# A change to a kernel

A Trainium2 kernel in raw Bass. Each change is traced through the code before it is run; then its result is given, and at the end why.

## The inputs

From the reference program:

~~~python
kernel_name = 'mk_gnn_preln_d1_gnn_r64_b75b6d'
_drawn_inputs = setup_inputs
def setup_inputs(seed: int=0):
    np.random.seed(seed)
    _w = jnp.asarray
    def _rec_inputs():
        import jax
        import jax.numpy as jnp
        _gk = jax.random.key(seed)
        x = -0.000202 + 1 * jax.random.normal(jax.random.fold_in(_gk, 1), (100000, 128), jnp.float32)
        src = jax.random.randint(jax.random.fold_in(_gk, 2), (50000,), 0, 100000, jnp.int32)
        dst = jax.random.randint(jax.random.fold_in(_gk, 3), (50000,), 0, 100000, jnp.int32)
        _o = jnp.argsort(dst, stable=True)
        src = src[_o]
        dst = dst[_o]
        edge_type_4 = jax.random.randint(jax.random.fold_in(_gk, 12), (50000,), 0, 4, jnp.int32)
        return (x, src, dst, edge_type_4)
    x, src, dst, edge_type_4 = _rec_inputs()
    def _L0_gnn_setup():
        import jax, jax.numpy as jnp
        import numpy as np
        N_NODES = 50000
        N_EDGES = 10000
        HIDDEN = 128
        EDGE_TYPES = 4
        key = jax.random.key(seed)
        ks = jax.random.split(key, 12)
        H, T = (HIDDEN, EDGE_TYPES)
        s1 = 1.0 / np.sqrt(2 * H)
        s2 = 1.0 / np.sqrt(H)
        return {'x': jax.random.normal(ks[0], (N_NODES, H), dtype=jnp.float32), 'edge_index': jax.random.randint(ks[1], (2, N_EDGES), 0, N_NODES, dtype=jnp.int64), 'edge_type': jax.random.randint(ks[2], (N_EDGES,), 0, T, dtype=jnp.int64), 'W1': jax.random.uniform(ks[3], (T, 2 * H, H), jnp.float32, -s1, s1), 'b1': jax.random.uniform(ks[4], (T, H), jnp.float32, -s1, s1), 'W2': jax.random.uniform(ks[5], (T, H, H), jnp.float32, -s2, s2), 'b2': jax.random.uniform(ks[6], (T, H), jnp.float32, -s2, s2), 'W_ih': jax.random.uniform(ks[7], (3 * H, H), jnp.float32, -s2, s2), 'W_hh': jax.random.uniform(ks[8], (3 * H, H), jnp.float32, -s2, s2), 'b_ih': jax.random.uniform(ks[9], (3 * H,), jnp.float32, -s2, s2), 'b_hh': jax.random.uniform(ks[10], (3 * H,), jnp.float32, -s2, s2)}
    _L0_gnn_all = _L0_gnn_setup()
    _L0_gnn_in = {k: v for k, v in _L0_gnn_all.items() if k in ('W1', 'b1', 'W2', 'b2', 'W_ih', 'W_hh', 'b_ih', 'b_hh')}
    del _L0_gnn_all
    return {'x': x, 'src': src, 'dst': dst, 'edge_type_4': edge_type_4, 'L0_gnn_W1': _L0_gnn_in['W1'], 'L0_gnn_b1': _L0_gnn_in['b1'], 'L0_gnn_W2': _L0_gnn_in['W2'], 'L0_gnn_b2': _L0_gnn_in['b2'], 'L0_gnn_W_ih': _L0_gnn_in['W_ih'], 'L0_gnn_W_hh': _L0_gnn_in['W_hh'], 'L0_gnn_b_ih': _L0_gnn_in['b_ih'], 'L0_gnn_b_hh': _L0_gnn_in['b_hh']}
def setup_inputs(seed=0):
    import zlib
    import numpy as np
    out = dict(_drawn_inputs(seed))
    spreads = {}
    factors = {'L0_gnn_b1': 27.024, 'L0_gnn_b2': 6.062, 'L0_gnn_b_hh': 4.909, 'L0_gnn_b_ih': 2.683}
    for name, (base, spread) in spreads.items():
        noise = np.random.default_rng([zlib.crc32(name.encode()), seed]).standard_normal(out[name].shape)
        drawn = base * np.exp(spread * noise) if base else spread * noise
        out[name] = jnp.asarray(drawn.astype(out[name].dtype))
    for name, factor in factors.items():
        out[name] = (out[name] * factor).astype(out[name].dtype)
    return out
~~~

## The kernel

This version passes the check below. Parts that the changes do not touch are left out, as marked.

~~~python
from contextlib import ExitStack
import concourse.bass as bass
from concourse import mybir
F32 = mybir.dt.float32
F32R = mybir.dt.float32r
I32 = mybir.dt.int32
ALU = mybir.AluOpType
ACT = mybir.ActivationFunctionType
AX_X = mybir.AxisListType.X
P = 128
D = 128
TYPES = 4
TILES = 4
GROUP = TILES * P
HALF = GROUP // 2
WIN = 64
EPS = 1e-5
RSQRT_SEED = 0x5F3759DF
CAP_TILES = 102
CAP = CAP_TILES * P
# ... lines 21 to 24 left out
UNROLL = 8
# ... lines 26 to 29 left out
PIECES = (32, 16, 8)
FIRST_PIECES = (26, 13)
LONGEST = PIECES[0]
# ... lines 33 to 35 left out
PICK_OPS = 22
# ... lines 37 to 43 left out
def pieces_of(k):
    return FIRST_PIECES if k == 0 else PIECES
# ... lines 46 to 63 left out
def gnn_layer(nc, x, edge_rows, dst_cols, dst_flat, types, W1, b1, W2, b2, WihT, WhhT, b_ih, b_hh, out):
    NODES = x.shape[0]
    NG = groups_of(NODES)
    EG = edge_rows.shape[1]
    ECOLS = EG * TILES
    EROWS = ECOLS * P
    SEGMENTS = -(-ECOLS // P)
    BOUNDS = 2 * NG
    BP = BOUNDS // 4
# ... lines 73 to 77 left out
    DENSE = TYPES * CAP
# ... lines 79 to 84 left out
    with ctx:
        def sb(name, shape, dt=F32):
            return ctx.enter_context(nc.sbuf_tensor(name, shape, dt))
        def sem(name):
            return ctx.enter_context(nc.semaphore(name))
        iota_i = sb("iota_i", [P, HALF], I32)
        iota = sb("iota", [P, HALF])
        part_i = sb("part_i", [P, 1], I32)
        part = sb("part", [P, 1])
        ident = sb("ident", [P, P])
# ... lines 95 to 113 left out
        row_is = sb("row_is", [P, 2])
        records = sb("records", [P, ECOLS, 2], I32)
        dst_i = sb("dst_i", [P, ECOLS], I32)
# ... lines 117 to 123 stand in the diff
        rank_i = sb("rank_i", [P, 4], I32)
        ranked = sb("ranked", [P, 4, TYPES + 1])
        count = sb("count", [P, 4, TYPES])
        starts_f = sb("starts_f", [P, 4, TYPES])
        starts_i = sb("starts_i", [P, 16], I32)
        starts_two = sb("starts_two", [BP, 2, 16], I32)
        starts = sb("starts_row", [1, 4 * BOUNDS], I32)
        limit_i = sb("limit_i", [P, 16], I32)
# ... lines 132 to 135 left out
        general = sb("general", [1, 1], I32)
# ... lines 137 to 175 left out
        type_rows = borrow(n_t[:], 0, GROUP).bitcast(I32).rearrange("p (k c) -> p k c", k=TILES)
        type_rows_f = borrow(n_t[:], GROUP, GROUP).rearrange("p (k c) -> p k c", k=TILES)
        edge_cols = borrow(n_n[:], 0, 2 * ECOLS).bitcast(I32).rearrange("p (g k) -> p g k", k=2 * TILES)
# ... lines 179 to 185 left out
        found_f = n_n[:].rearrange("p r w -> p (r w)").rearrange("p (b k c) -> p b k c", b=4, k=2)
        smaller = borrow(n_zc[:], 0, 4 * P).rearrange("p (b c) -> p b c", b=4)
        mine = borrow(n_zc[:], 4 * P, 4 * P).rearrange("p (b c) -> p b c", b=4)
# ... lines 189 to 193 left out
        ends = n_d[:].rearrange("p r w -> p (r w)").bitcast(I32).rearrange("p (k e c) -> p k e c", k=SEGMENTS, e=2)
        keys = borrow(n_out[:], 0, 2 * SEGMENTS * P).bitcast(I32).rearrange("p (k s c) -> p k s c", k=SEGMENTS, s=2)
        masks = n_sel[:].rearrange("p r k w -> p (r k w)").rearrange("p (k t c) -> p k t c", k=SEGMENTS, t=TYPES)
        pick_in = borrow(n_h[:], 0, 2 * P).rearrange("p (s c) -> p s c", s=2)
        tops, heights = (borrow(n_h[:], at * P, 2 * LONGEST).rearrange("p (s n) -> p s n", s=2) for at in (2, 3))
        forward, levels = (borrow(n_h[:], at * P, 2 * LONGEST).bitcast(I32).rearrange("p (s n) -> p s n", s=2)
                           for at in (4, 5))
        key_rise = borrow(n_h[:], 6 * P, P)
        key_level = borrow(n_h[:], 7 * P, P).bitcast(I32)
        early = e_msg[:].rearrange("p r t w -> p (r t w)")[:, UNROLL // 2 * 520:].bitcast(F32)
        picks_0 = early[:, 0:4 * P].bitcast(I32).rearrange("p (t s w) -> p t s w", t=TYPES, s=2)
        real, kind_rows = early[:, 6 * P:7 * P], early[:, 7 * P:8 * P]
# ... lines 206 to 211 stand in the diff
        list_base_i = spare_i[:, SEGMENTS * ROW_COLS:SEGMENTS * ROW_COLS + TYPES]
        list_base = spare[:, SEGMENTS * ROW_COLS:SEGMENTS * ROW_COLS + TYPES]
        first_row = rows_work[:, 0:TYPES]
        over = rows_work[:, TYPES:TYPES + len(PIECES) * TYPES].rearrange("p (z t) -> p z t", z=len(PIECES))
# ... lines 216 to 226 stand in the diff
        g_r = borrow(n_e[:], 0, 4 * D).rearrange("p (k d) -> p k d", k=4)
        g_msg = borrow(n_e[:], 4 * D, D)
        g_spread = borrow(n_e[:], 5 * D, D)
# ... lines 230 to 235 left out
        g_idx = sb("g_idx", [P, 3], I32)
# ... lines 237 to 245 left out
        bank = [ctx.enter_context(nc.psum_tensor(f"bank{b}", [P, GROUP], F32)) for b in range(8)]
        BT, BA, BRZ, BHN, BIN, BE0, BE1 = (0, 1), 2, 3, 4, 5, 6, 7
        hidden_part = slice(0, 2 * P)
        message_part = slice(2 * P, 4 * P)
# ... lines 250 to 255 stand in the diff
        s_split = sem("s_split")
        s_prep = sem("s_prep")
        s_passed = sem("s_passed")
# ... lines 259 to 261 left out
        s_src = sem("s_src")
        s_src_turned = sem("s_src_turned")
        s_counted = sem("s_counted")
        s_based = sem("s_based")
        s_rowed = sem("s_rowed")
        s_pick = sem("s_pick")
# ... lines 268 to 310 left out
        l_listed = [[sem(f"l_listed{k}_{pair_}") for pair_ in range(2)] for k in range(SEGMENTS)]
# ... lines 312 to 355 left out
        NODE_TILES = NG * TILES
# ... lines 357 to 359 left out
        CHECK_STEP = 14
        block = ctx.enter_context(nc.Block())
        TAIL = NODES - (NG - 1) * GROUP
        parts = [(k, min(P, TAIL - k * P)) for k in range(TILES) if TAIL > k * P]
        def unit_rows(table, q, pair_):
            two = table[2 * pair_ * CAP:2 * (pair_ + 1) * CAP, :].rearrange("(t c) w -> c t w", t=2)
# ... lines 366 to 379 stand in the diff
                load_segment(k)
            sp.dma_start(dst_i[:], dst_cols).then_inc(s_dst, 16)
            sp.dma_start(ends_types[:, 0, :], dst_flat[0:EROWS].rearrange("(c p) -> c p", p=P)).then_inc(s_table, 16)
            sp.dma_start(ends_types[:, 1, :], types[0, :].rearrange("(c p) -> c p", p=P)).then_inc(s_table, 16)
            sp.wait_ge(s_spread, 1)
            sp.dma_start(lists[0:TYPES * CAP, :].rearrange("(p c) k -> p (c k)", p=P), spread_rows).then_inc(s_padded, 16)
# ... lines 386 to 392 left out
            sp.dma_start(b2_two[:], b2.rearrange("(a t) o -> a (t o)", a=1).to_broadcast([P, TYPES * D])
                         ).then_inc(s_weights, 16)
            def load_rows(q, m):
# ... lines 396 to 402 stand in the diff
            for n in range(2):
                sp.dma_start(pairs[:, n, :], dst_flat[n:n + EROWS].rearrange("(p c) -> p c", p=P)
                             ).then_inc(s_pairs, 16)
            def starts_and_general(i):
# ... lines 407 to 413 left out
                    sp.dma_start(starts[:], starts_dram[0:4 * BOUNDS].rearrange("(a n) -> a n", a=1)
                                 ).then_inc(s_starts, 16)
                if i == GENERAL_STEP:
# ... lines 417 to 424 stand in the diff
                            sp.dma_start(node_sums[bass.ds(n * P, P), :], g_zero).then_inc(g_cleared, 16)
                        sp.dma_start(node_sums[NG * GROUP:NG * GROUP + P, :], g_zero).then_inc(g_cleared, 16)
                        sp.wait_ge(g_scattered, 16 * ECOLS)
# ... lines 428 to 436 left out
            def step(i, m):
# ... lines 438 to 445 left out
                if isinstance(i, int) and i == LIST_HEAD - 1:
                    for k in range(segment_of(q) + 1, SEGMENTS):
                        for pair_ in range(2):
                            wait_listed(k, pair_)
# ... lines 450 to 479 left out
        def _(pool):
# ... lines 481 to 503 left out
            def wait_half(h):
                job, side = h // 2, h % 2
                pool.wait_ge(s_pick, PICK_OPS * (job + 1))
                pool.wait_ge(s_rowed, 1 if job < TYPES else SEGMENTS)
# ... lines 508 to 551 left out
            def relative_tags(g, m):
# ... lines 553 to 560 left out
                G.tensor_tensor(n_rel[:, s % 2, :].rearrange("p (h k) -> p h k", h=2),
                                n_win[:, s, :, TAG].bitcast(F32).rearrange("p (h k) -> p h k", h=2),
                                base[:, bass.ds(2 * g, 2)].unsqueeze(2).to_broadcast([P, 2, 2]), ALU.add).then_inc(n_reled, 1)
            def half_of(i):
# ... lines 565 to 571 stand in the diff
                    pool.wait_ge(l_loaded[m % UNROLL], uses(i, m % UNROLL, UNROLL, 16))
                    if due(i - 7):
                        pool.wait_ge(e_normed, i - 7)
# ... lines 575 to 598 left out
        def _(dve):
            V = nc.vector
            chain = [0]
            def link(ins):
                chain[0] += 1
# ... lines 604 to 609 stand in the diff
                V.memset(turn_mask[:], 0)
                V.memset(odd[:], 0.0)
                V.memset(bn[:], 0.0)
                V.memset(ones128[:], 1.0)
                dve.wait_ge(s_iota, 1)
                link(V.tensor_copy(part[:], part_i[:]))
                link(V.tensor_copy(iota[:], iota_i[:]))
                V.tensor_scalar(above_r[:], iota[:, 0:P], part[:], None, ALU.is_gt)
                V.tensor_copy(ones_r[:], ones128[:])
                V.tensor_scalar(value_mask[:], part_i[:], 0.0, float((1 << VALUE_BITS) - 1), ALU.mult, ALU.add)
                V.tensor_scalar(level_mask[:], part_i[:], 0.0, float(SPAN << VALUE_BITS), ALU.mult, ALU.add)
                V.tensor_copy(spare_rows, spare_rows_i)
                V.tensor_copy(list_base, list_base_i)
                link(V.tensor_scalar(ident[:], iota[:, 0:P], part[:], None, ALU.is_equal))
# ... lines 624 to 642 stand in the diff
                link(V.tensor_copy(last_f[rows, k:k + 1], ends[rows, k, 1, P - 1:P]))
                V.tensor_scalar(far_end[rows, k:k + 1], first_f[rows, k:k + 1], float(SPAN), None, ALU.add)
                link(V.tensor_scalar(key_top[rows, k:k + 1], first_f[rows, k:k + 1],
                                     float(SPAN + (KEY_ONE >> VALUE_BITS)), float(1 << VALUE_BITS), ALU.add, ALU.mult))
                link(V.tensor_scalar(key_rise[rows, :], ends[rows, k, 1, :], -float(1 << VALUE_BITS), key_top[rows, k:k + 1],
# ... lines 648 to 655 stand in the diff
            def row_segment(k):
                rows = slice(0, seg_rows[k])
                n = seg_rows[k]
                dve.wait_ge(s_based, k + 1)
                link(V.scalar_tensor_tensor(out=found_here[rows, :], in0=bank[2][rows, k * TYPES:(k + 1) * TYPES],
                                            scalar=float(max(P * (k * P // TILES - MARGIN), 0)),
                                            in1=counted[rows, k, 0:TYPES], op0=ALU.is_ge, op1=ALU.mult))
                V.tensor_tensor(first_row[rows, :], bank[2][rows, k * TYPES:(k + 1) * TYPES], list_base[rows, :], ALU.add)
                for z, size in enumerate(pieces_of(k)):
                    ins = V.tensor_scalar(over[rows, z, :], found_here[rows, :], float(size), None, ALU.is_ge)
                link(ins)
                for z, size in enumerate(pieces_of(k)):
                    V.scalar_tensor_tensor(out=chosen[rows, z, :], in0=found_here[rows, :], scalar=float(2 * size),
                                           in1=over[rows, z, :], op0=ALU.is_le if z == 0 else ALU.is_lt, op1=ALU.mult)
                    V.scalar_tensor_tensor(out=target[rows, z, 1, :], in0=found_here[rows, :], scalar=-float(size),
                                           in1=first_row[rows, :], op0=ALU.add, op1=ALU.add)
# ... lines 672 to 682 stand in the diff
                out = (picks_0[rows, t] if k == 0 else picks[rows, job - TYPES]).rearrange("p s (n e) -> p s n e", e=2)
                def after(n):
                    dve.wait_ge(s_pick, PICK_OPS * job + n)
                V.tensor_tensor(pick_in[rows], keys[rows, k].bitcast(F32),
                                masks[rows, k, t, :].bitcast(F32).unsqueeze(1).to_broadcast([seg_rows[k], 2, P]), ALU.mult
                                ).then_inc(s_pick, 1)
                after(1)
                for n in range(LONGEST // 8):
                    cols = slice(8 * n, 8 * n + 8)
                    for side in range(2):
                        if n:
                            after(4 * n - 2 + side)
                            V.match_replace(out=pick_in[rows, side, :], in_to_replace=tops[rows, side, 8 * n - 8:8 * n],
                                            in_values=pick_in[rows, side, :], imm_value=0.0).then_inc(s_pick, 1)
                    for side in range(2):
                        if n:
                            after(4 * n + side)
                        V.max(out=tops[rows, side, cols], in_=pick_in[rows, side, :]).then_inc(s_pick, 1)
                after(15)
                V.tensor_tensor(forward[rows], tops[rows].bitcast(I32),
                                turn_mask[rows].unsqueeze(2).to_broadcast([seg_rows[k], 2, LONGEST]), ALU.bitwise_xor
                                ).then_inc(s_pick, 1)
                after(16)
                V.tensor_tensor(levels[rows], forward[rows],
                                level_mask[rows].unsqueeze(2).to_broadcast([seg_rows[k], 2, LONGEST]), ALU.bitwise_and
                                ).then_inc(s_pick, 1)
                for side in range(2):
                    turned = forward[rows, side, ::-1] if side else forward[rows, side, :]
                    V.tensor_tensor(out[:, side, :, 0], turned, value_mask[rows].to_broadcast([seg_rows[k], LONGEST]),
                                    ALU.bitwise_and).then_inc(s_pick, 1)
                after(17)
                V.tensor_scalar(heights[rows], levels[rows], -1.0 / (1 << VALUE_BITS), far_end[rows, k:k + 1], ALU.mult, ALU.add
                                ).then_inc(s_pick, 1)
                after(20)
# ... lines 717 to 733 stand in the diff
                V.tensor_copy(type_cols, bank[0][:, 0:ECOLS]).then_inc(g_type_rows, 1)
                dve.wait_ge(g_type_rows, 2)
                for t in range(TYPES):
                    V.tensor_scalar(place, type_cols, float(t), None, ALU.is_equal).then_inc(g_type_rows, 1)
                    dve.wait_ge(g_type_rows, 3 + 2 * t)
                    V.scalar_tensor_tensor(out=is_type[:, t, :], in0=dst_f[:], scalar=float(NODES), in1=place,
                                           op0=ALU.is_lt, op1=ALU.mult).then_inc(g_type_rows, 1)
                    dve.wait_ge(g_type_rows, 4 + 2 * t)
            def prepare_weights():
                dve.wait_ge(s_weights, 16 * N_WEIGHTS)
                dve.wait_ge(s_split, N_SPLITS)
                V.tensor_tensor(whh_lo[:], whh[:], whh_hi[:].bitcast(F32), ALU.subtract)
                V.tensor_tensor(wih_lo[:], wih[:], wih_hi[:].bitcast(F32), ALU.subtract)
# ... lines 747 to 750 left out
                V.scalar_tensor_tensor(out=b2_rows[:], in0=b2_lo[:].bitcast(F32), scalar=row_is[:, 1:2],
                                       in1=b2_parts[:], op0=ALU.mult, op1=ALU.add).then_inc(s_edges_ready, 1)
                link(V.tensor_tensor(bsum[:], bih[:], bhh[:], ALU.add))
                V.tensor_scalar(bneg[:], bsum[:], -1.0, None, ALU.mult).then_inc(s_gates_ready, 1)
                V.tensor_scalar(base[:], base_i[:], -1.0, None, ALU.mult).then_inc(s_bases, 1)
            def rank_bounds():
                V.tensor_copy(bound[:], bound_i[:])
                link(V.tensor_copy(bound_line, bound_line_i))
                for k in range(SEGMENTS):
                    rows = slice(0, seg_rows[k])
                    ins = V.tensor_scalar(passed[rows, k, :], bound_line[rows, :], last_f[rows, k:k + 1], None, ALU.is_gt)
                ins.then_inc(s_passed, 1)
            def take_ranks():
                dve.wait_ge(s_ranked, 1)
                link(V.tensor_copy(ranked[:], bank[3][:, 0:4 * (TYPES + 1)].rearrange("p (b t) -> p b t", b=4)))
                V.tensor_scalar(rank_i[:], ranked[:, :, TYPES], float(ECOLS - 1), None, ALU.min).then_inc(s_rank_i, 1)
            def list_totals():
                link(V.tensor_copy(listed[:], bank[3][:, 64:64 + SEGMENTS * TYPES].rearrange("p (k t) -> p k t", k=SEGMENTS)))
                for k in range(1, SEGMENTS):
# ... lines 770 to 783 stand in the diff
                link(V.tensor_tensor(descends, pairs[:, 0, :], pairs[:, 1, :], ALU.is_gt))
                V.tensor_reduce(odd[:, 0:1], descends, AX_X, ALU.add)
                list_totals()
                sizes = sized[:].rearrange("p (k t) -> p k t", k=SEGMENTS)
                for k in range(SEGMENTS - 1):
                    link(V.tensor_scalar(short[:, k, :], listed[:, SEGMENTS - 1, :],
                                         float(P * ((k + 1) * P // TILES - MARGIN)), None, ALU.min))
                link(V.tensor_tensor(short[:], listed[:, 0:SEGMENTS - 1, :], short[:], ALU.is_lt))
                V.tensor_reduce(odd[:, 1:2], short[:].rearrange("p k t -> p (k t)"), AX_X, ALU.add)
                V.tensor_scalar(sizes[:, 0, :], counted[:, 0, 0:TYPES], float(2 * FIRST_PIECES[0]), None, ALU.is_gt)
                link(V.tensor_scalar(sizes[:, 1:, :], counted[:, 1:, 0:TYPES], float(2 * LONGEST), None, ALU.is_gt))
                link(V.tensor_reduce(odd[:, 5:6], sized[:], AX_X, ALU.add))
                V.scalar_tensor_tensor(out=sizes[:, 0, :], in0=counted[:, 0, 0:TYPES], scalar=float(FIRST_PIECES[-1]),
# ... lines 797 to 814 left out
                for t in range(TYPES):
                    ins = V.scalar_tensor_tensor(out=late[0:BP, :, t], in0=limits[0:BP, :, t], scalar=float(t * CAP),
# ... lines 817 to 819 left out
                V.tensor_reduce(odd_sum[:], odd[:], AX_X, ALU.add).then_inc(s_odd, 1)
                dve.wait_ge(s_odd_summed, 1)
                V.tensor_scalar(general[:], bank[BT[0]][0:1, 0:1], 0.5, None, ALU.is_gt).then_inc(s_general, 1)
            def general_sums():
                dve.wait_ge(s_general, 1)
                with dve.If(dve.value_load(general[:], min_val=0, max_val=1) > 0):
                    type_edges()
                    V.memset(g_zero, 0.0).then_inc(g_blank, 1)
                    with dve.Fori(0, ECOLS) as c:
# ... lines 829 to 832 left out
                        V.tensor_copy(g_idx[:, 2:3], dst_i[:, bass.ds(c, 1)]).then_inc(g_indexed, 1)
# ... lines 834 to 838 left out
                        V.tensor_scalar(g_spread, ones128[:], g_dst[:], None, ALU.mult).then_inc(g_spreaded, 1)
# ... lines 840 to 844 left out
                        V.scalar_tensor_tensor(out=g_shift[:], in0=g_mv[:, :, 0], scalar=-1.0, in1=g_rstd[:],
                                               op0=ALU.mult, op1=ALU.mult).then_inc(g_ops, 1)
# ... lines 847 to 855 left out
                        for t in range(TYPES):
                            ins = V.tensor_scalar(g_r[:, t, :], bank[1][:, t * D:(t + 1) * D], b1_cols[:, t:t + 1], 0.0,
                                                  ALU.add, ALU.max)
                        ins.then_inc(g_relued, 1)
                        dve.wait_ge(g_messaged, 4 * c + 1)
                        V.tensor_scalar(g_msg, bank[2][:, 0:D], g_types[:, 0:1], None, ALU.mult).then_inc(g_messaged, 1)
                        for t in range(1, TYPES):
                            dve.wait_ge(g_messaged, 4 * c + 1 + t)
                            ins = V.scalar_tensor_tensor(out=g_msg, in0=bank[2][:, t * D:(t + 1) * D],
                                                         scalar=g_types[:, t:t + 1], in1=g_msg,
                                                         op0=ALU.mult, op1=ALU.add)
                            if t < TYPES - 1:
                                ins.then_inc(g_messaged, 1)
                            else:
                                ins.then_inc(g_ops, 1)
                        dve.wait_ge(g_across, c + 1)
                        V.tensor_scalar(g_same, bank[3][:, 0:D], g_dst[:], None, ALU.is_equal).then_inc(g_samed, 1)
# ... lines 873 to 875 left out
                    V.tensor_copy(g_tag[:], part[:]).then_inc(g_blank, 1)
                    dve.wait_ge(g_blank, 2)
                    with dve.Fori(0, NODE_TILES) as n:
# ... lines 879 to 882 left out
                        V.tensor_scalar(g_tag[:], g_tag[:], float(P), None, ALU.add).then_inc(g_blank, 1)
                        dve.wait_ge(g_blank, 2 * n + 4)
                        V.tensor_tensor(g_row_out[:, D:2 * D].bitcast(F32R), g_row_in, g_row_out[:, 0:D],
                                        ALU.subtract).then_inc(g_split, 1)
                    dve.wait_ge(s_starts, 16)
                    windows = starts[:].rearrange("p (b t) -> p b t", t=TYPES)
                    for t in range(TYPES):
                        ins = V.tensor_scalar(windows[:, :, t], base_i[0:1, :], DENSE + t * WIN, None, ALU.add)
                    ins.then_inc(g_starts, 1)
# ... lines 892 to 900 left out
            def node_stats(g, m, batch_m):
                s, r, slot = m % UNROLL, batch_m % 4, batch_m % UNROLL // 4
                tail = isinstance(g, int) and g == NG - 1
                dve.wait_ge(n_loaded[s], uses(g, s, UNROLL, 16) + (16 * (len(parts) - 1) if tail else 0))
# ... lines 905 to 908 left out
            def newton(first, n, slot):
                dve.wait_ge(ln_ops, first * (LN_ROOTS // 4) + n + 1)
                old, new = ((root, root2), (root2, root), (root, rstd[:, slot, :]))[n // 4]
                if n % 4 == 0:
                    ins = V.tensor_tensor(root_t[:], old[:], old[:], ALU.mult)
                elif n % 4 == 1:
                    ins = V.tensor_tensor(root_u[:], root_t[:], half_var[:], ALU.mult)
                elif n % 4 == 2:
                    ins = V.tensor_scalar(root_t[:], root_u[:], -1.0, 1.5, ALU.mult, ALU.add)
                elif n < 11:
                    ins = V.tensor_tensor(new[:], root_t[:], old[:], ALU.mult)
                else:
# ... lines 921 to 924 left out
                    V.tensor_tensor(new, root_t[:], old[:], ALU.mult).then_inc(ln_rooted, 4)
                    return
                ins.then_inc(ln_ops, 1)
            def ln_part(i, m, place):
# ... lines 929 to 939 left out
                elif (third, place) == (0, 7):
                    dve.wait_ge(ln_vared, first + 4)
                    V.tensor_scalar(root[:].bitcast(I32), half_var[:].bitcast(I32), -0.5, float(RSQRT_SEED - (1 << 22)),
                                    ALU.mult, ALU.add).then_inc(ln_ops, 1)
# ... lines 944 to 949 left out
                elif (third, place) == (2, 3):
                    dve.wait_ge(ln_rooted, first + 4)
                    V.scalar_tensor_tensor(out=shift[:, slot, :], in0=bn[:, slot, :, 1], scalar=-1.0, in1=rstd[:, slot, :],
                                           op0=ALU.mult, op1=ALU.mult).then_inc(ln_shifted, 4)
            def low_half(i, m):
                q, s = i - 10, (m - 10) % UNROLL
                if within(q, UNITS):
                    dve.wait_ge(e_high, q + 1)
                    V.tensor_tensor(e_msg[:, s, :, D:2 * D],
                                    bank[BE1][:, message_part].rearrange("p (t d) -> p t d", t=2),
                                    e_msg[:, s, :, 0:D].bitcast(F32), ALU.subtract).then_inc(e_low, 1)
            def step(i, m):
                g, s = i - LAG - 2, (m - LAG - 2) % 4
                if within(g, NG):
# ... lines 964 to 966 left out
                    V.tensor_tensor(n_out[:, s, :], n_xh[:, s, :], bank[BHN][:], ALU.subtract).then_inc(n_outed, 1)
# ... lines 968 to 972 left out
                if within(g, NG):
# ... lines 974 to 976 left out
                    for k in range(4):
                        ins = V.tensor_scalar(n_sel[:, s % 2, k, :], iota[:], n_rel[:, s % 2, k:k + 1], None, ALU.is_equal)
                    ins.then_inc(n_seled, 1)
# ... lines 980 to 984 left out
                if within(g, NG):
# ... lines 986 to 989 left out
                    V.scalar_tensor_tensor(out=bank[BIN][:], in0=bank[BHN][:], scalar=bhh[:, 2:3], in1=n_r[:, s, :],
                                           op0=ALU.add, op1=ALU.mult).then_inc(n_ted, 1)
# ... lines 992 to 997 left out
                if within(g, NG):
                    dve.wait_ge(n_hhi, g + 1)
                    V.tensor_tensor(n_h_lo[:, s % 2, :], bank[BT[s % 2]][:], n_h_hi[:, s % 2, :].bitcast(F32),
                                    ALU.subtract).then_inc(n_hlo, 1)
                ln_part(i, m, 4)
                if within(g, NG):
                    dve.wait_ge(n_ahi, g + 1)
                    V.tensor_tensor(n_a_lo[:, s % 2, :], bank[BA][:], n_a_hi[:, s % 2, :].bitcast(F32),
                                    ALU.subtract).then_inc(n_alo, 1)
# ... lines 1007 to 1019 left out
                if within(g, NG):
                    dve.wait_ge(n_ned, g + 1)
                    V.tensor_tensor(n_d[:, s, :], bank[BT[s]][:], n_n[:, s, :], ALU.subtract).then_inc(n_ded, 1)
                ln_part(i, m, 6)
                if within(g, NG):
                    dve.wait_ge(n_zed, g + 1)
                    dve.wait_ge(n_ded, g + 1)
                    if due(g - 1):
                        dve.wait_ge(n_back, g - 1)
# ... lines 1029 to 1035 stand in the diff
                        row_segment(k)
                for job in jobs_of(i):
                    pick_job(job)
                if isinstance(i, int) and i == 1:
# ... lines 1040 to 1044 left out
                if isinstance(i, int) and i == CHECK_STEP:
                    check_inputs()
                if isinstance(i, int) and i == GENERAL_STEP:
                    general_sums()
# ... lines 1049 to 1055 stand in the diff
            count_segment(0)
            key_segment(0)
            row_segment(0)
            for job in range(TYPES):
# ... lines 1060 to 1062 left out
        @block.scalar
        def _(act):
            A = nc.scalar
# ... lines 1066 to 1071 stand in the diff
                return (m - 7) % UNROLL // 4, 8 * third
            def normalise_edges(i, m, tiles):
                q, s = i - 7, (m - 7) % UNROLL
# ... lines 1075 to 1079 left out
                for k in tiles:
                    last = A.activation(e_h[:, s % 2, k, :], e_x[:, s, k, :], ACT.Relu,
# ... lines 1082 to 1084 left out
            def normalise_nodes(i, m, tiles):
                g, s = i - LAG + 2, (m - LAG + 2) % UNROLL
                if not within(g, NG):
# ... lines 1088 to 1094 stand in the diff
                for k in tiles:
                    cols = slice(k * D, (k + 1) * D)
                    last = A.activation(n_h[:, s % 2, cols], n_x[:, s, cols], ACT.Relu,
# ... lines 1098 to 1101 left out
            def load_x(i, m):
# ... lines 1103 to 1107 left out
                if isinstance(g, int) and g == NG - 1:
                    for k, rows in parts:
                        act.dma_start(n_x[0:rows, s, k * D:(k + 1) * D],
                                      x[g * GROUP + k * P:g * GROUP + k * P + rows, :]).then_inc(n_loaded[s], 16)
# ... lines 1112 to 1121 left out
            def store_out(i, m):
# ... lines 1123 to 1130 left out
                else:
                    act.dma_start(out[bass.ds(g * GROUP, GROUP), :].rearrange("(k p) d -> p k d", p=P),
                                  n_out[:, s, :].rearrange("p (k d) -> p k d", k=TILES)).then_inc(n_stored[s], 16)
            def step(i, m):
                normalise_edges(i, m, (0, 1))
                g, s = i - LAG, (m - LAG) % 2
                if within(g, NG):
# ... lines 1138 to 1140 left out
                    A.activation(n_r[:, s, :], bank[BRZ][:], ACT.Sigmoid, bias=bsum[:, 0:1]).then_inc(n_red, 1)
# ... lines 1142 to 1144 left out
                if within(q, UNITS):
# ... lines 1146 to 1148 left out
                    A.activation(e_ht[:, s, :], bank[BE0][:], ACT.Copy).then_inc(e_evaced, 1)
                g, s = i - LAG + 1, (m - LAG + 1) % 2
                if within(g, NG):
# ... lines 1152 to 1154 left out
                    A.activation(n_h_hi[:, s, :], bank[BT[s]][:], ACT.Copy).then_inc(n_hhi, 1)
                normalise_nodes(i, m, (0,))
                if within(g, NG):
                    act.wait_ge(n_summed, g + 1)
                    A.activation(n_a_hi[:, s, :], bank[BA][:], ACT.Copy).then_inc(n_ahi, 1)
# ... lines 1160 to 1173 left out
                if within(g, NG):
# ... lines 1175 to 1177 left out
                    A.activation(n_n[:, s, :], bank[BIN][:], ACT.Tanh, bias=bih[:, 2:3]).then_inc(n_ned, 1)
                load_x(i, m)
                if within(g, NG):
# ... lines 1181 to 1183 left out
                    A.activation(n_zc[:, s, :], bank[BRZ][:], ACT.Sigmoid, bias=bneg[:, 1:2],
# ... lines 1185 to 1187 left out
                if within(q, UNITS):
                    act.wait_ge(e_messaged, q + 1)
                    act.wait_ge(e_tagged, q + 1)
                    A.activation(e_msg[:, s, :, 0:D], bank[BE1][:, message_part].rearrange("p (t d) -> p t d", t=2),
                                 ACT.Copy).then_inc(e_high, 1)
            pipeline(nc, act, LAST, LOOP_END, step)
        @block.tensor
        def _(pe):
# ... lines 1196 to 1204 stand in the diff
                for earlier in range(k):
# ... lines 1206 to 1211 stand in the diff
            for b in range(4):
                o = bank[3][:, b * (TYPES + 1):(b + 1) * (TYPES + 1)]
                for k in range(SEGMENTS):
                    rows = slice(0, seg_rows[k])
                    T.matmul(o, passed[rows, k, b::4], counted[rows, k, :], start=k == 0, stop=k == SEGMENTS - 1)
            T.matmul(bank[3][:, 64:64 + SEGMENTS * TYPES], ones_r[:], counted_r[:, :, 0:TYPES], start=True, stop=True
# ... lines 1218 to 1220 left out
            T.matmul(bank[BIN][:], ones_r[:], b2_rows[:], start=True, stop=True)
# ... lines 1222 to 1234 left out
            def general_sums():
                pe.wait_ge(s_general, 1)
                with pe.If(pe.value_load(general[:], min_val=0, max_val=1) > 0):
# ... lines 1238 to 1241 left out
                    with pe.Fori(0, ECOLS) as c:
# ... lines 1243 to 1247 left out
                        T.transpose(bank[3][:, 0:P], g_spread, ident[:]).then_inc(g_across, 1)
# ... lines 1249 to 1262 left out
                        T.matmul(bank[4][:, 0:D], g_same, g_msg, start=True, stop=True).then_inc(g_added, 1)
# ... lines 1264 to 1347 left out
def kernel(**inputs):
# ... lines 1349 to 1351 left out
    src, dst, types = (np.asarray(inputs[n]) for n in ("src", "dst", "edge_type_4"))
# ... lines 1353 to 1381 left out
~~~

## The check

Each version is built for the chip and then run in the instruction-level simulator with its race detector on. The run must end, and the outputs must be finite and agree with the reference within bounds. A version can fail by a data race, a semaphore race, a deadlock, NaN or inf, wrong values, a read of memory that it has not written, or a refusal by the build. The simulator fills memory that was never written with NaN and refuses most reads of bytes that still belong to an earlier tile.

## Change 1, to the kernel above

~~~diff
--- before.py
+++ after.py
@@ -117,7 +117,7 @@
         dst_f = sb("dst_f", [P, ECOLS])
         is_type = sb("is_type", [P, TYPES, ECOLS], F32R)
         list_rows = sb("list_rows", [P, SEGMENTS, len(PIECES), 2, TYPES], I32)
-        picks = sb("picks", [P, (SEGMENTS - 1) * TYPES, 2, 2 * LONGEST], I32)
+        picks = sb("picks", [P, (SEGMENTS - 2) * TYPES + 1, 2, 2 * LONGEST], I32)
         rows_now = sb("rows_now", [P, UNROLL, 2, 2], I32)
         bound_i = sb("bound_i", [P, 4], I32)
         bound = sb("bound", [P, 4])
@@ -206,6 +206,7 @@
         spare_i, spare = early[:, 8 * P:9 * P].bitcast(I32), early[:, 9 * P:10 * P]
         rows_work = early[:, 10 * P:11 * P]
         src_f = early[:, 11 * P:11 * P + ECOLS]
+        src_tail = early[:, 11 * P + ECOLS:12 * P + ECOLS]
         ROW_COLS = 2 * len(PIECES) * TYPES
         spare_rows_i = spare_i[:, 0:SEGMENTS * ROW_COLS].rearrange("p (k z s t) -> p k z s t", k=SEGMENTS, z=len(PIECES), s=2)
         spare_rows = spare[:, 0:SEGMENTS * ROW_COLS].rearrange("p (k z s t) -> p k z s t", k=SEGMENTS, z=len(PIECES), s=2)
@@ -216,11 +217,16 @@
         chosen = rows_work[:, 16:16 + len(PIECES) * TYPES].rearrange("p (z t) -> p z t", z=len(PIECES))
         found_here = rows_work[:, 96:96 + TYPES]
         target = rows_work[:, 32:32 + ROW_COLS].rearrange("p (z s t) -> p z s t", z=len(PIECES), s=2)
+        own_target = rows_work[:, 64:64 + 2 * len(PIECES)].rearrange("p (z s) -> p z s", z=len(PIECES))
         value_mask = sb("value_mask", [P, 1], I32)
         level_mask = sb("level_mask", [P, 1], I32)
         turn_mask = sb("turn_mask", [P, 2], I32)
         counted = sb("counted", [P, SEGMENTS, TYPES + 1])
         counted_r = sb("counted_r", [P, SEGMENTS, TYPES + 1], F32R)
+        own_from = sb("own_from", [P, TYPES + 1])
+        own_is = sb("own_is", [P, TYPES])
+        own_kind = sb("own_kind", [P, 1])
+        own_count = sb("own_count", [P, 1])
         g_x = borrow(n_d[:], 0, 2 * D).rearrange("p (k d) -> p k d", k=2)
         g_h = borrow(n_d[:], 2 * D, 2 * D).rearrange("p (k d) -> p k d", k=2)
         g_ht = borrow(n_d[:], 4 * D, 2 * D)
@@ -250,6 +256,8 @@
         s_edges = sem("s_edges")
         s_dst = sem("s_dst")
         s_rows = [sem(f"s_rows{k}") for k in range(SEGMENTS)]
+        s_blank = sem("s_blank")
+        s_kept = sem("s_kept")
         s_weights = sem("s_weights")
         s_pairs = sem("s_pairs")
         s_iota = sem("s_iota")
@@ -366,14 +374,23 @@
             return two[bass.ds((q - pair_) * (P // 2), P), :, :]
         def segment_of(q):
             return min(SEGMENTS - 1, -(-(q // 2 + 1 + MARGIN) // (P // TILES)) - 1)
-        seg_rows = [min(P, ECOLS - k * P) for k in range(SEGMENTS)]
+        true_rows = [min(P, ECOLS - k * P) for k in range(SEGMENTS)]
+        FOLDED = SEGMENTS - 1
+        SHARE = P // TYPES
+        tail = true_rows[FOLDED]
+        assert tail <= SHARE
+        seg_rows = true_rows[:FOLDED] + [P]
+        JOBS = FOLDED * TYPES + 1
         @block.sync
         def _(sp):
             def load_segment(k):
-                rows = slice(0, seg_rows[k])
-                flat = slice(k * P * P, k * P * P + seg_rows[k] * P)
-                sp.dma_start(type_rows[rows, k, :], types[0, flat].rearrange("(c p) -> c p", p=P)).then_inc(s_rows[k], 16)
-                sp.dma_start(ends[rows, k, 1, :], dst_flat[flat].rearrange("(c p) -> c p", p=P)).then_inc(s_rows[k], 16)
+                flat = slice(k * P * P, k * P * P + true_rows[k] * P)
+                if k == FOLDED:
+                    sp.wait_ge(s_blank, 1)
+                for t in range(TYPES if k == FOLDED else 1):
+                    rows = slice(t * SHARE, t * SHARE + true_rows[k])
+                    sp.dma_start(type_rows[rows, k, :], types[0, flat].rearrange("(c p) -> c p", p=P)).then_inc(s_rows[k], 16)
+                    sp.dma_start(ends[rows, k, 1, :], dst_flat[flat].rearrange("(c p) -> c p", p=P)).then_inc(s_rows[k], 16)
             load_segment(0)
             sp.dma_start(edge_cols, edge_rows).then_inc(s_edges, 16)
             for k in range(1, SEGMENTS):
@@ -396,7 +413,10 @@
                 s = m % UNROLL
                 sp.dma_start(rows_now[:, s], unit_rows(lists, q, m % 2)).then_inc(l_loaded[s], 16)
             def wait_listed(k, pair_):
-                sp.wait_ge(l_listed[k][pair_], 2 * len(pieces_of(k)) * 16)
+                if k == FOLDED:
+                    sp.wait_ge(l_listed[k][0], len(pieces_of(k)) * 16)
+                else:
+                    sp.wait_ge(l_listed[k][pair_], 2 * len(pieces_of(k)) * 16)
             for q in range(2):
                 wait_listed(0, q)
                 load_rows(q, q)
@@ -417,8 +437,8 @@
                     sp.wait_ge(s_general, 1)
                     with sp.If(sp.value_load(general[:], min_val=0, max_val=1) > 0):
                         for k in range(SEGMENTS):
-                            sp.dma_start(type_rows[0:seg_rows[k], k, :],
-                                         types[0, k * P * P:k * P * P + seg_rows[k] * P].rearrange("(c p) -> c p", p=P)
+                            sp.dma_start(type_rows[0:true_rows[k], k, :],
+                                         types[0, k * P * P:k * P * P + true_rows[k] * P].rearrange("(c p) -> c p", p=P)
                                          ).then_inc(g_typed, 16)
                         sp.wait_ge(g_blank, 1)
                         with sp.Fori(0, NODE_TILES) as n:
@@ -565,7 +585,7 @@
                 if not isinstance(i, int) or i < WRITE_FROM or (i - WRITE_FROM) % WRITE_EVERY:
                     return None
                 h = 2 * TYPES + (i - WRITE_FROM) // WRITE_EVERY
-                return h if h < 2 * TYPES * SEGMENTS else None
+                return h if h < 2 * JOBS else None
             def step(i, m):
                 h = half_of(i)
                 if within(i, UNITS):
@@ -604,6 +624,9 @@
                 ins.then_inc(s_prep, 1)
                 dve.wait_ge(s_prep, chain[0])
             def begin():
+                V.memset(type_rows[:, FOLDED, :], 0)
+                V.memset(ends[:, FOLDED, 1, :], NG * GROUP).then_inc(s_blank, 1)
+                V.memset(src_tail, 0.0)
                 V.memset(counted[:], 0.0)
                 V.memset(first_f[:], 0.0)
                 V.memset(last_f[:], 0.0)
@@ -624,19 +647,32 @@
                 V.tensor_tensor(turn_mask[:, 1:2], value_mask[:], level_mask[:], ALU.bitwise_or)
             def count_segment(k):
                 rows = slice(0, seg_rows[k])
-                dve.wait_ge(s_rows[k], 32)
+                dve.wait_ge(s_rows[k], 32 * (TYPES if k == FOLDED else 1))
                 link(V.tensor_scalar(real[rows, :], ends[rows, k, 1, :], float(NODES), None, ALU.is_lt))
                 link(V.scalar_tensor_tensor(out=kind_rows[rows, :], in0=type_rows[rows, k, :], scalar=1.0,
                                             in1=real[rows, :], op0=ALU.add, op1=ALU.mult))
-                for t in range(TYPES):
-                    ins = V.tensor_scalar(masks[rows, k, t, :], kind_rows[rows, :], float(t + 1), None, ALU.is_equal)
-                link(ins)
-                V.memset(counted[rows, k, TYPES:], 1.0)
-                link(V.tensor_reduce(counted[rows, k, 0:TYPES], masks[rows, k, :, :].bitcast(F32), AX_X, ALU.add))
+                V.memset(counted[0:true_rows[k], k, TYPES:], 1.0)
+                if k == FOLDED:
+                    link(V.tensor_scalar(own_from[:], iota[:, 0:TYPES + 1], float(SHARE), part[:], ALU.mult, ALU.is_le))
+                    V.tensor_tensor(own_is[:], own_from[:, 0:TYPES], own_from[:, 1:TYPES + 1], ALU.subtract)
+                    link(V.tensor_reduce(own_kind[:], own_from[:, 0:TYPES], AX_X, ALU.add))
+                    link(V.tensor_scalar(masks[rows, k, 0, :], kind_rows[rows, :], own_kind[:], None, ALU.is_equal))
+                    link(V.tensor_reduce(own_count[:], masks[rows, k, 0, :].bitcast(F32), AX_X, ALU.add))
+                    link(V.tensor_scalar(counted[:, k, 0:TYPES], own_is[:], own_count[:], None, ALU.mult))
+                else:
+                    for t in range(TYPES):
+                        ins = V.tensor_scalar(masks[rows, k, t, :], kind_rows[rows, :], float(t + 1), None, ALU.is_equal)
+                    link(ins)
+                    link(V.tensor_reduce(counted[rows, k, 0:TYPES], masks[rows, k, :, :].bitcast(F32), AX_X, ALU.add))
                 V.tensor_copy(counted_r[:, k, :], counted[:, k, :]).then_inc(s_counted, 1)
             def turn_sources():
                 dve.wait_ge(s_edges, 16)
                 V.tensor_copy(src_f.rearrange("p (g j) -> p g j", j=TILES), edge_cols[:, :, 0:TILES]).then_inc(s_src, 1)
+            def turn_tail():
+                dve.wait_ge(s_src, 1)
+                V.tensor_copy(src_tail.rearrange("p (t r) -> p t r", t=TYPES)[:, :, 0:tail],
+                              src_f[:, FOLDED * P:FOLDED * P + tail].unsqueeze(1).to_broadcast([P, TYPES, tail])
+                              ).then_inc(s_src, 1)
             def key_segment(k):
                 rows = slice(0, seg_rows[k])
                 V.tensor_copy(first_f[rows, k:k + 1], ends[rows, k, 1, 0:1])
@@ -648,8 +684,9 @@
                                      ALU.mult, ALU.add))
                 V.tensor_scalar(key_level[rows, :], key_rise[rows, :], float(KEY_ONE),
                                 float(KEY_ONE + (SPAN << VALUE_BITS)), ALU.max, ALU.min)
-                dve.wait_ge(s_src_turned, SEGMENTS)
-                link(V.tensor_copy(ends[rows, k, 0, :], bank[1][rows, k * P:(k + 1) * P]))
+                dve.wait_ge(s_src_turned, SEGMENTS if k == FOLDED else FOLDED)
+                turned = bank[4][:, 0:P] if k == FOLDED else bank[1][:, k * P:(k + 1) * P]
+                link(V.tensor_copy(ends[rows, k, 0, :], turned))
                 link(V.tensor_tensor(keys[rows, k, 0, :], key_level[rows, :], ends[rows, k, 0, :], ALU.bitwise_or))
                 link(V.tensor_tensor(keys[rows, k, 1, :], keys[rows, k, 0, :],
                                      turn_mask[rows, 1:2].to_broadcast([seg_rows[k], P]), ALU.bitwise_xor))
@@ -672,11 +709,18 @@
                 nz = len(pieces_of(k))
                 link(V.tensor_copy(target[rows, 0:nz, 0, :],
                                    first_row[rows, :].unsqueeze(1).to_broadcast([n, nz, TYPES])))
-                link(V.tensor_tensor(target[rows, 0:nz], target[rows, 0:nz], spare_rows[rows, k, 0:nz], ALU.subtract))
+                spare_k = spare_rows[rows, k, 0:nz]
+                if k == FOLDED:
+                    spare_k = spare_rows[rows, k, 0:nz, :, 0:1].to_broadcast([n, nz, 2, TYPES])
+                link(V.tensor_tensor(target[rows, 0:nz], target[rows, 0:nz], spare_k, ALU.subtract))
                 link(V.tensor_tensor(target[rows, 0:nz], target[rows, 0:nz],
                                      chosen[rows, 0:nz].unsqueeze(2).to_broadcast([n, nz, 2, TYPES]), ALU.mult))
-                V.tensor_tensor(list_rows[rows, k, 0:nz], target[rows, 0:nz], spare_rows[rows, k, 0:nz], ALU.add
-                                ).then_inc(s_rowed, 1)
+                if k == FOLDED:
+                    link(V.tensor_reduce(own_target, target[rows, 0:nz], AX_X, ALU.add))
+                    V.tensor_tensor(list_rows[rows, k, 0:nz, :, 0], own_target, spare_rows[rows, k, 0:nz, :, 0], ALU.add
+                                    ).then_inc(s_rowed, 1)
+                else:
+                    V.tensor_tensor(list_rows[rows, k, 0:nz], target[rows, 0:nz], spare_k, ALU.add).then_inc(s_rowed, 1)
             def pick_job(job):
                 k, t = job // TYPES, job % TYPES
                 rows = slice(0, seg_rows[k])
@@ -717,17 +761,11 @@
                 for side in range(2):
                     turned = heights[rows, side, ::-1] if side else heights[rows, side, :]
                     V.tensor_scalar(out[:, side, :, 1], turned, float(NODES - 1), 0.0, ALU.min, ALU.max).then_inc(s_pick, 1)
-            def keep_records():
-                dve.wait_ge(s_dst, 16)
-                V.tensor_copy(dst_f[:], dst_i[:])
-                for k in range(2):
-                    V.tensor_copy(records[:, :, k:k + 1].rearrange("p (g j) a -> p g (j a)", j=TILES),
-                                  edge_cols[:, :, k * TILES:(k + 1) * TILES])
             def type_edges():
                 link(V.memset(type_rows_f, 0.0))
                 dve.wait_ge(g_typed, 16 * SEGMENTS)
                 for k in range(SEGMENTS):
-                    rows = slice(0, seg_rows[k])
+                    rows = slice(0, true_rows[k])
                     ins = V.tensor_copy(type_rows_f[rows, k, :], type_rows[rows, k, :])
                 ins.then_inc(g_type_rows, 1)
                 dve.wait_ge(g_type_turned, 1)
@@ -770,14 +808,19 @@
                     link(V.tensor_tensor(listed[:, k, :], listed[:, k, :], listed[:, k - 1, :], ALU.add))
             def find_starts():
                 dve.wait_ge(s_found, 16 * 4)
+                dve.wait_ge(s_kept, 3)
                 link(V.tensor_copy(found_f, found))
                 link(V.tensor_tensor(smaller, found_f[:, :, 0], bound[:].unsqueeze(2).to_broadcast([P, 4, P]), ALU.is_lt))
                 for t in range(TYPES):
-                    link(V.scalar_tensor_tensor(out=mine, in0=found_f[:, :, 1], scalar=float(t), in1=smaller,
-                                                op0=ALU.is_equal, op1=ALU.mult))
-                    link(V.tensor_reduce(count[:, :, t:t + 1].rearrange("p b a -> p (b a)"), mine, AX_X, ALU.add))
-                    link(V.scalar_tensor_tensor(out=starts_f[:, :, t], in0=ranked[:, :, t], scalar=float(t * CAP),
-                                                in1=count[:, :, t], op0=ALU.add, op1=ALU.add))
+                    for b in range(4):
+                        ins = V.scalar_tensor_tensor(out=mine[:, b, :], in0=found_f[:, b, 1], scalar=float(t),
+                                                     in1=smaller[:, b, :], op0=ALU.is_equal, op1=ALU.mult,
+                                                     accum_out=count[:, b, t:t + 1])
+                    link(ins)
+                    V.scalar_tensor_tensor(out=starts_f[:, :, t], in0=ranked[:, :, t], scalar=float(t * CAP),
+                                           in1=count[:, :, t], op0=ALU.add, op1=ALU.add).then_inc(s_prep, 1)
+                    chain[0] += 1
+                dve.wait_ge(s_prep, chain[0])
                 V.tensor_copy(starts_i[:], starts_f[:].rearrange("p b t -> p (b t)")).then_inc(s_starts_i, 1)
             def check_inputs():
                 dve.wait_ge(s_pairs, 32)
@@ -1029,7 +1072,7 @@
                     V.tensor_tensor(n_e[:, s, :], n_d[:, s, :], n_zc[:, s, :], ALU.mult).then_inc(n_eed, 1)
                 ln_part(i, m, 7)
                 if isinstance(i, int) and i == 0:
-                    keep_records()
+                    turn_tail()
                     for k in range(1, SEGMENTS):
                         count_segment(k)
                         key_segment(k)
@@ -1049,7 +1092,7 @@
             def jobs_of(i):
                 if not isinstance(i, int) or not 1 <= i < CHECK_STEP:
                     return range(0)
-                total, steps = TYPES * (SEGMENTS - 1), CHECK_STEP - 1
+                total, steps = JOBS - TYPES, CHECK_STEP - 1
                 return range(TYPES + total * (i - 1) // steps, TYPES + total * i // steps)
             begin()
             turn_sources()
@@ -1066,6 +1109,12 @@
             act.wait_ge(s_weights, 16 * N_WEIGHTS)
             for full, high in ((whh, whh_hi), (wih, wih_hi), (b2_two, b2_hi)):
                 A.activation(high[:], full[:], ACT.Copy).then_inc(s_split, 1)
+            act.wait_ge(s_dst, 16)
+            A.activation(dst_f[:], dst_i[:], ACT.Copy).then_inc(s_kept, 1)
+            act.wait_ge(s_edges, 16)
+            for k in range(2):
+                A.activation(records[:, :, k:k + 1].rearrange("p (g j) a -> p g (j a)", j=TILES),
+                             edge_cols[:, :, k * TILES:(k + 1) * TILES], ACT.Copy).then_inc(s_kept, 1)
             def wait_norm(i, m):
                 third = (m - 7) % 4
                 act.wait_ge(ln_shifted, i - 7 - third + 4)
@@ -1088,7 +1137,7 @@
                     return
                 slot, col = wait_norm(i, m)
                 if 0 in tiles and isinstance(g, int) and g == 0:
-                    act.wait_ge(s_pick, PICK_OPS * SEGMENTS * TYPES)
+                    act.wait_ge(s_pick, PICK_OPS * JOBS)
                 if 0 in tiles and due(g - 1):
                     act.wait_ge(n_turned, g - 1)
                     act.wait_ge(n_xhed, g - 1)
@@ -1196,9 +1245,8 @@
             T = nc.tensor
             pe.wait_ge(s_src, 1)
             pe.wait_ge(s_counted, 1)
-            for k in range(SEGMENTS):
-                T.transpose(bank[1][0:seg_rows[k], k * P:(k + 1) * P], src_f[:, k * P:k * P + seg_rows[k]], ident[:]
-                            ).then_inc(s_src_turned, 1)
+            for k in range(FOLDED):
+                T.transpose(bank[1][:, k * P:(k + 1) * P], src_f[:, k * P:(k + 1) * P], ident[:]).then_inc(s_src_turned, 1)
             def place_segment(k):
                 pe.wait_ge(s_counted, k + 1)
                 o = bank[2][0:seg_rows[k], k * TYPES:(k + 1) * TYPES]
@@ -1206,6 +1254,8 @@
                     T.matmul(o, ones_r[:, 0:seg_rows[k]], counted_r[:, earlier, 0:TYPES], start=earlier == 0, stop=False)
                 T.matmul(o, above_r[:, 0:seg_rows[k]], counted_r[:, k, 0:TYPES], start=k == 0, stop=True).then_inc(s_based, 1)
             place_segment(0)
+            pe.wait_ge(s_src, 2)
+            T.transpose(bank[4][:, 0:P], src_tail, ident[:]).then_inc(s_src_turned, 1)
             for k in range(1, SEGMENTS):
                 place_segment(k)
             pe.wait_ge(s_passed, 1)
~~~

### Trace

1. Hunks in order.
- `picks` goes from 12 to `(SEGMENTS - 2) * TYPES + 1` entries.
- `src_tail` is a new view in `early`.
- `own_target`, `own_from`, `own_is`, `own_kind`, `own_count`, `s_blank` and `s_kept` are new.
- `seg_rows` becomes 128 for the last segment, and `true_rows`, `FOLDED`, `SHARE` and `JOBS` are added.
- `load_segment` loads the last segment four times, at partitions 0, 32, 64 and 96.
- `wait_listed`, `half_of`, `jobs_of` and the ACT `s_pick` wait get new counts, and the general reload takes `true_rows`.
- `begin` blanks the folded rows.
- `count_segment`, `key_segment` and `row_segment` get a folded branch, and `turn_tail` is new.
- `keep_records` moves from DVE to ACT.
- `find_starts` uses `accum_out`.
- PE transposes three segments into bank 1 and the tail into bank 4.

2. Sizes. 50000 edges in groups of 512 give 98 groups, so `ECOLS` = 392 and `SEGMENTS` = 4. `true_rows` = 128, 128, 128, 8, so `tail` = 8 <= `SHARE` = 32, `FOLDED` = 3 and `JOBS` = 13. Job 12 gives k = 3, t = 0 and uses `picks[rows, 8]`, the last of 9 entries. `picks` shrinks by 3*2*64*4 = 1536 B per partition, more than the new small tensors take.

3. Does `src_tail` fit? It covers columns 1800 to 1928 of `early`. The stride 520 over 8 slots leaves 4160 - 2080 = 2080 columns, so it fits, directly after `src_f`. Its bytes lie in slot 7 of `e_msg`. Could a pipeline writer reach slot 7 before PE reads it? `real` (slot 5) and `chosen` in `rows_work` (slot 6) were already used by DVE in step 0, and `row_segment(3)` now follows the `s_src_turned` wait for 4. A slot-7 write ordered after `row_segment(3)` is therefore also after the PE read. The pool lines that touch `e_msg` are left out, and no printed line breaks that order.

4. Blank and load. DVE issues `V.memset(type_rows[:, FOLDED, :], 0)`, then the `ends` memset with `s_blank`. VectorE is strict FIFO by the Trainium skill's PSUM page, and the drain before the next start means the second memset's completion follows the first. SP waits `s_blank` 1 before the eight DMAs. They increment `s_rows[3]` by 8*16 = 128, and the wait is `32 * TYPES` = 128. `begin` waits for nothing from SP before its memsets, so no cycle forms. Rows outside 0-7, 32-39, 64-71 and 96-103 hold type 0 and dst 100352.

5. Counting. `own_from[p, j]` = (32j <= p). For p = 35 it is 1,1,0,0,0, so `own_is` = 0,1,0,0 and `own_kind` = 2. For p = 127 it is 1,1,1,1,0 and the kind is 4. Blank rows have `real` = 0, hence kind 0, which equals no `own_kind`. Each read of a fresh value follows a `link`; `own_is` is unlinked itself but three links precede its reader. Column `TYPES` is 1 on rows 0-7 only, the rest being zeroed in `begin`, so the row rank still counts 8 rows. `passed` on rows 8 to 127 multiplies either a real row's type count or zero.

6. Placement. `above_r[p, c]` is c > p, so output row 35 sums rows 0-34. In column 1 only rows 32-34 of the folded segment contribute, and those are the earlier rows of that type. The other columns are non-zero, so could they leak? `found_here` multiplies by `counted`, zero for foreign types. Then `over` is 0 and `chosen` is 0. The reduce over X yields (first - spare) for the own type, and adding the type-0 spare row gives the right target, or the spare row itself. `own_target` is columns 64-70 of `rows_work`, clear of `target` (32-56) and `found_here` (96-100).

7. Are spare rows valid on partitions 8-127 for k = 3? `V.tensor_copy(spare_rows, spare_rows_i)` copies all partitions. The iota that fills the source is left out, so its values and bounds cannot be formed here.

8. Sources. `turn_tail` copies `src_f[:, 384:392]` to columns 32t + 0..7 of `src_tail`, the rest being 0.0 from `begin`. Its increment brings `s_src` to 2. PE waits 2 and transposes into `bank[4][:, 0:P]`, so row 32t + r holds the 128 sources of tail row r, matching `ends`. `s_src` has only DVE increments in order, and the wait for 1 is already past on PE.

9. Does the later transpose close a cycle? PE order: three transposes, `place_segment(0)`, wait `s_src` 2, transpose, `place_segment(1)`. DVE needs `s_src_turned` 3 for `key_segment(0)` and `s_based` 1 for `row_segment(0)`, both before PE's new wait. In step 0, `turn_tail` comes first, then `key_segment(1)` needs 3 and `key_segment(3)` needs 4. No cycle.

10. Banks. While DVE reads bank 1 for keys, PE may write bank 4 or 2. `row_segment(k)` reads bank 2 after `s_based` k+1, and `place_segment(k+1)` needs `s_counted` k+2, which DVE gives only later. Bank 4 is `BHN`, whose printed use is by node groups at `LAG`; DVE's read in step 0 is earlier work of the same queue. The PE node lines are left out.

11. Jobs and waits. `jobs_of` gives 4 + 9(i-1)//13 up to 4 + 9i//13: i = 1 is empty, i = 7 gives job 8 - 1 + 1 = 8 up to 8.
Correction: i = 7 gives range(8, 8), empty (9*6//13 = 4, 9*7//13 = 4), and i = 13 gives range(12, 13). All of 4..12 are covered. The ACT wait is 22*13, the exact total. `half_of` ends at h = 25, job 12.

12. `wait_listed(3, ...)`. Before, a pair of types gave 2*3*16 = 96, hence 48 per type job. Job 12 alone gives 48 on the semaphore of t = 0, and both pairs now wait on `l_listed[3][0]` for 48. The pool's increments are left out, but the ratio agrees.

13. ACT copies. `dst_f`, `dst_i`, `records` and `edge_cols` are all SBUF, legal for ScalarE. Its fp32 path is exact below 2^24, and values stay near 100352. The waits are `s_dst` 16 and `s_edges` 16. `found_f` overwrites `edge_cols`' bytes in `n_n`; `dve.wait_ge(s_kept, 3)` precedes it, and `turn_sources` is earlier on DVE. Printed DVE readers of `dst_f` sit in the general branch. The three increments are all from one in-order engine.

14. `find_starts`. For each t, four instructions write `mine[:, b, :]` and `count[:, b, t:t+1]`, and a `link` follows. The `starts_f` instruction increments without a wait, `chain[0]` grows with it, and the next link waits for the larger total. The next t touches other `count` columns, and the last `wait_ge` covers `starts_f`. The skill describes an accumulator output but does not say which operator this form folds with. A sum is the meaning that makes the replaced reduce equal, and a multiply would give zeros. This stays a small doubt.

15. Weighing. No printed line gives a fault. The riskiest new access is the read of `bank[4]` in `key_segment(3)`, closed by `dve.wait_ge(s_src_turned, SEGMENTS if k == FOLDED else FOLDED)` against the PE transpose behind `pe.wait_ge(s_src, 2)`. Next is the reuse of `n_n`, closed by the `s_kept` wait. The residual risks are the hidden spare-row values and the accumulation operator. The forecast is a pass.

Verdict before the run: it passes the check (chance of passing: 82 in 100).

### Result

The version passed the check. It also gave the right result on a Trainium2 chip.

## Why change 1 passed

A near version failed with a data race:

~~~text
PsumBankConflict: PSUM bank conflict (core 0): DVE READ(bank1) and the earlier PE WRITE(bank1) both use PSUM bank 1, partitions 0-31, and nothing orders them: the earlier instruction is PE instruction #5 and engine DVE is only synchronized with PE instructions through #4.
Prior Instruction I-19247 :  PE Matmult wait:S[s_src]>=2 out=[dt.float32@bank1_set+384:[[512, 128], [1, 128]]] in=[dt.float32@ident_set:[[128, 128], [1, 128]], dt.float32@e_msg_set+3880:[[4160, 128], [1, 128]]] start_tensor_calc=True stop_tensor_calc=True is_transpose=True tile_size=(128, 128) tile_position=(0, 0)  update:S[s_src_turned]++1
[cut]
~~~

From that version to this one:

~~~diff
--- before.py
+++ after.py
@@ -686,5 +686,6 @@
                                 float(KEY_ONE + (SPAN << VALUE_BITS)), ALU.max, ALU.min)
                 dve.wait_ge(s_src_turned, SEGMENTS if k == FOLDED else FOLDED)
-                link(V.tensor_copy(ends[rows, k, 0, :], bank[1][rows, k * P:(k + 1) * P]))
+                turned = bank[4][:, 0:P] if k == FOLDED else bank[1][:, k * P:(k + 1) * P]
+                link(V.tensor_copy(ends[rows, k, 0, :], turned))
                 link(V.tensor_tensor(keys[rows, k, 0, :], key_level[rows, :], ends[rows, k, 0, :], ALU.bitwise_or))
                 link(V.tensor_tensor(keys[rows, k, 1, :], keys[rows, k, 0, :],
@@ -1255,5 +1256,5 @@
             place_segment(0)
             pe.wait_ge(s_src, 2)
-            T.transpose(bank[1][:, FOLDED * P:(FOLDED + 1) * P], src_tail, ident[:]).then_inc(s_src_turned, 1)
+            T.transpose(bank[4][:, 0:P], src_tail, ident[:]).then_inc(s_src_turned, 1)
             for k in range(1, SEGMENTS):
                 place_segment(k)
~~~

The easiest place to break is the late tail transpose, issued after `place_segment(0)` and `pe.wait_ge(s_src, 2)`. `turn_tail()` releases it. DVE then runs `count_segment(1)` and `key_segment(1)`, whose wait is only `s_src_turned` 3, so nothing orders that key read with the tail transpose.

In this version the read is `bank[1]` and the transpose writes `bank[4][:, 0:P]`, so they may overlap in time. Of the key reads, only that of `key_segment(3)` takes bank 4, after waiting for 4.

The near version wrote the tail to columns 384-511 of bank 1. The message names PE instruction #5, a transpose with `S[s_src]>=2` and output `bank1_set+384`, and a DVE read of bank 1 synchronized only through #4. Three transposes and one placing matmul make #4. That fits `key_segment(1)` (likely; the message does not print the DVE instruction): `row_segment(0)` has waited `s_based` 1, and `s_based` 2 comes later. The columns read, 128-255, differ from those written.

The rule comes from the message and the Trainium skill's PSUM page: two engines on one bank and quadrant must be ordered, whatever the columns. Raising the wait to 4 for all segments would not fit `key_segment(0)`, which precedes `turn_tail()` on DVE.

The rest of the fold holds by `own_is`, the zero `chosen` of foreign types, and `s_kept`.

The trace in hindsight. The forecast was right. Step 10 decided it: it has DVE reading bank 1 while PE may write bank 4. It did not say that a tail in bank 1 would conflict, and step 15 credited only the wait for 4.

Step 4 is false in "the drain before the next start means the second memset's completion follows the first": the Trainium skill says the drain is a start-to-start gap, not a data-visibility fence, and an unheld op starts earlier. Step 11's "i = 7 gives job 8 - 1 + 1 = 8 up to 8" was false; its own correction, range(8, 8), is right.

Step 10 is incomplete where it gives bank 4's printed use as the node groups: the general branch of PE also writes `bank[4][:, 0:D]`.

Steps 3, 7, 10 and 12 rested on left-out lines. The result agrees, for these inputs, with right spare-row values and with an `accum_out` that sums in step 14, but the general branch could hide a fault in either.

To carry over. When one of several PE writes to a PSUM bank is moved later, check that each other engine's access to that bank and quadrant, whatever its columns, is ordered with the late write, either behind it or ahead of it; otherwise the late write needs a bank or quadrant that no unordered access uses.
